# A change to a kernel

A Trainium2 kernel in raw Bass. Each change is traced through the code before it is run; then its result is given, and at the end why.

## The inputs

From the reference program:

~~~python
kernel_name = 'mk_flamingo_gated_d1_seqx_r4_d9bd2f'
~~~

The reference program's inputs, by name, type and shape:

~~~text
x: float32 [4, 1024, 256]
ctx_768: float32 [4, 154, 192]
g_xattn: float32 [1]
g_ffn: float32 [1]
L0_xattn_Wq: float32 [256, 1024]
L0_xattn_Wk: float32 [192, 1024]
L0_xattn_Wv: float32 [192, 1024]
L0_xattn_Wo: float32 [1024, 256]
L0_xattn_bo: float32 [256]
L0_ffn_up: float32 [8, 512, 256]
L0_ffn_gate: float32 [8, 512, 256]
L0_ffn_down: float32 [8, 256, 512]
L0_ffn_router: float32 [8, 256]
L0_ffn_w_up_s: float32 [512, 256]
L0_ffn_w_gate_s: float32 [512, 256]
L0_ffn_w_down_s: float32 [256, 512]
~~~

## The kernel

This version passes the check below. Parts that the changes do not touch are left out, as marked.

~~~python
from contextlib import ExitStack
import concourse.bass as bass
from concourse import mybir
P = 128
ALU = mybir.AluOpType
ACT = mybir.ActivationFunctionType
F32 = mybir.dt.float32
F32R = mybir.dt.float32r
I32 = mybir.dt.int32
BF16 = mybir.dt.bfloat16
AX_X = mybir.AxisListType.X
EPS = 1e-5
TILES = 4
BLK = TILES * P
def first(n):
    return isinstance(n, int) and n == 0
def attention(nc, x, ctxT, g_xattn, Wq, Wk, Wv, Wo, bo, x1_dram, xn2_dram):
# ... lines 18 to 31 left out
    with ExitStack() as ctx:
        def sb(name, shape, dt=F32):
            return ctx.enter_context(nc.sbuf_tensor(name, shape, dt))
        def sem(name):
            return ctx.enter_context(nc.semaphore(name))
# ... lines 37 to 95 left out
        def _(sp):
# ... lines 97 to 105 left out
            sp.sem_inc(cx_lo, 1)
# ... lines 107 to 124 left out
            sp.sem_inc(x1_out, 1)
            with sp.Fori(0, B - 1) as b:
# ... lines 127 to 134 left out
        def _(pool):
            pool.sem_inc(xn2_out, 1)
            pool.sem_inc(xn_done, 1)
            pool.sem_inc(xn2_done, 1)
# ... lines 139 to 145 left out
            def apply_ln1(n, k):
                pool.wait_ge(ln1, n + 1)
                pool.wait_ge(xn2_out, 16 * (n - 1) + 1 if not first(n) else 1)
                pool.sem_inc(pool_go, 1)
                for t in range(TILES):
                    pool.tensor_scalar(xn[:, t, :], xw[:, k, t, :], sc[0][:, 3, t:t + 1], sc[0][:, 4, t:t + 1],
                                       ALU.mult, ALU.add).then_inc(xn_done, 1)
            def add_bias(n, k):
                pool.wait_ge(xn_done, 4 * n + 5)
                pool.tensor_tensor(xw[:, k], xw[:, k], tbo[:, :].unsqueeze(1).broadcast_to([P, TILES, D]),
                                   ALU.add).then_inc(xb_done, 1)
            def apply_ln2(n, k, last):
# ... lines 158 to 160 left out
                pool.sem_inc(pool_go, 1)
                for t in range(TILES):
                    i = pool.tensor_scalar(xn[:, t, :], xw[:, k, t, :], sc[1][:, 3, t:t + 1], sc[1][:, 4, t:t + 1],
                                           ALU.mult, ALU.add)
# ... lines 165 to 189 left out
            with pool.Fori(0, B - 1) as b:
# ... lines 191 to 195 left out
        def _(act):
            act.sem_inc(exp_done, 4)
            def weight_high(i):
                _, w, p, m, stage = WEIGHTS[i]
                act.wait_ge(w_in[i], 16)
                act.copy(w[0][:, :, :].rearrange("p k n -> p (k n)"), stage[0:p]).then_inc(w_hi, 1)
            def xt_high(n, c):
                act.wait_ge(xt_done, 2 * n + c + 1)
                act.copy(xT[0][:, c, :], ps[:, BQ, :]).then_inc(xt_hi, 1)
            def q_high(n, p):
                act.wait_ge(q_done, 8 * n + p + 1)
                act.copy(qT[0][:, p % 4, :], ps[:, BQ, :]).then_inc(q_hi, 1)
# ... lines 208 to 216 left out
            def pt_high(n, p, c):
                act.wait_ge(t_done, 3 * (8 * n + p) + c + 5)
                act.copy(pT[0][0:CH[c][1], c, :], ps[0:CH[c][1], BT + (3 * p + c) % 2, :]).then_inc(pt_hi, 1)
            def o_high(n, p):
                act.wait_ge(pv_done, 8 * n + p + 1)
                act.copy(oT[0][:, p, :], ps[:, BV, :]).then_inc(o_hi, 1)
            def cx_high(b):
                act.wait_ge(kv_done, 8 * b + 1)
                act.wait_ge(cx_in, 48 * b + 48)
                act.copy(cx[0][:, :, :], cx_raw[:, :, :]).then_inc(cx_hi, 1)
# ... lines 227 to 233 left out
            def v_high(b, j):
                r, c = V_PARTS[j]
                act.wait_ge(kv_done, 8 * b + j + 6)
                act.copy(vst[0][r, :, c], ps[r, BT + j, :].rearrange("p (a d) -> p a d", d=DH)).then_inc(kv_hi, 1)
            def step(n, b, k, p, last):
                change = k == 1 and not last
                ahead = (n, p + 2) if p < 6 else (n + 1, 0) if p == 7 and not last else None
                if p < 7:
                    exps(n, p + 1, 3)
                pt_high(n, p, 0)
                if p == 6 and not last:
                    xt_high(n + 1, 1)
                if ahead:
                    exps(*ahead, 0)
                if p == 6 and change:
                    k_high(b + 1, 0)
                if p == 4:
                    o_high(n, p - 1)
                pt_high(n, p, 1)
                if p >= 1 and p != 4:
                    o_high(n, p - 1)
                if ahead:
                    exps(*ahead, 1)
                if p == 6 and change:
                    k_high(b + 1, 1)
                if p < 4:
                    q_high(n, p + 4)
                if p > 5 and not last:
                    q_high(n + 1, p - 6)
                pt_high(n, p, 2)
                if ahead:
                    exps(*ahead, 2)
                if p == 5 and not last:
                    xt_high(n + 1, 0)
                if p == 4 and change:
                    cx_high(b + 1)
                if p == 6 and change:
                    k_high(b + 1, 2)
                    k_high(b + 1, 3)
            def blk(n, b, k, last):
                for p in range(2, PAIRS):
                    step(n, b, k, p, last)
# ... lines 276 to 288 left out
                for p in range(2):
                    step(n + 1, b + k, 1 - k, p, False)
# ... lines 291 to 311 left out
            step(0, 0, 0, 0, False)
            weight_high(4)
            step(0, 0, 0, 1, False)
            with act.Fori(0, B - 1) as b:
# ... lines 316 to 320 left out
        def _(dve):
            def low(out, src, hi, done):
                dve.tensor_tensor(out, src, hi.bitcast(F32), ALU.subtract).then_inc(done, 1)
            dve.sem_inc(x1_done, 4)
            dve.sem_inc(o_lo, 1)
            dve.sem_inc(pt_lo, 2)
# ... lines 327 to 334 left out
            def scale_link(which, base, i, done):
# ... lines 336 to 338 left out
                if i == 0:
                    dve.sem_inc(dve_go, 1)
                    for t in range(TILES):
                        r = dve.bn_aggr(mv[which][:, t, :], st[which][:, t, :])
                elif i == 1:
                    r = dve.tensor_scalar(s[:, 0, :], v, EPS, None, ALU.add)
                elif i == 2:
                    r = dve.tensor_scalar(s[:, 1, :].bitcast(I32), s[:, 0, :].bitcast(I32), -0.5, float(0x5f3759df),
                                          ALU.mult, ALU.add)
# ... lines 348 to 353 left out
                else:
                    out = s[:, 1 if step_ < NEWTON - 1 else 3, :]
                    r = dve.scalar_tensor_tensor(out, s[:, 2, :], 1.5, s[:, 1, :], ALU.add, ALU.mult)
# ... lines 357 to 411 left out
            def residual(n, k, t):
# ... lines 413 to 415 left out
                dve.scalar_tensor_tensor(xw[:, k, t, :], ps[:, BT + t, 0:D], tg[:, 0:1], xw[:, k, t, :],
                                         ALU.mult, ALU.add).then_inc(x1_done, 1)
            def step(n, b, k, p, last):
# ... lines 419 to 473 left out
            def blk(n, b, k, last):
                for p in range(2, PAIRS):
                    step(n, b, k, p, last)
                if last:
                    o_low(n, 7)
                    dve.sem_inc(chain, STAT)
# ... lines 480 to 502 left out
                for p in range(2):
                    step(n + 1, b + k, 1 - k, p, False)
# ... lines 505 to 510 left out
            dve.sem_inc(chain, STAT)
# ... lines 512 to 531 left out
            step(0, 0, 0, 0, False)
            weight_low(4)
            step(0, 0, 0, 1, False)
            with dve.Fori(0, B - 1) as b:
# ... lines 536 to 540 left out
        def _(pe):
# ... lines 542 to 637 left out
            def step(n, b, k, p, last):
                change = k == 1 and not last
                here, nxt = (n, b, k), (n + 1, b + k, 1 - k)
                ahead = (*here, p + 2) if p < 6 else (*nxt, 0) if p == 7 and not last else None
                if ahead:
                    scores(*ahead, 0)
                if p == 6 and change:
                    project_k(b + 1, 0, n)
                transpose_p(*here, p, 0)
                if p == 6 and not last:
                    transposes(n + 1, 1)
                early = p == 4
                if p >= 1:
                    values(*here, p - 1, 1)
                if early:
                    values(*here, p - 1, 2)
                if ahead:
                    scores(*ahead, 1)
                if p == 6 and change:
                    project_k(b + 1, 1, n)
                transpose_p(*here, p, 1)
                if p >= 1 and not early:
                    values(*here, p - 1, 2)
                if ahead:
                    scores(*ahead, 2)
                if p == 6 and change:
                    project_k(b + 1, 2, n)
                if p < 4:
                    project_q(*here, p + 4)
                if p > 5 and not last:
                    project_q(*nxt, p - 6)
                transpose_p(*here, p, 2)
                if ahead:
                    scores(*ahead, 3)
                if p == 6 and change:
                    project_k(b + 1, 3, n)
                if p == 5 and not last:
                    transposes(n + 1, 0)
                values(*here, p, 0)
            def blk(n, b, k, last):
                nxt = (n + 1, b + k, 1 - k)
                for p in range(2, PAIRS):
                    step(n, b, k, p, last)
# ... lines 681 to 698 left out
                for p in range(2):
                    step(*nxt, p, False)
            pe.sem_inc(kv_done, 1)
            pe.sem_inc(t_done, 4)
# ... lines 703 to 719 left out
            for p in range(2):
                step(0, 0, 0, p, False)
            with pe.Fori(0, B - 1) as b:
# ... lines 723 to 726 left out
def feed_forward(nc, comb, x1_dram, g_ffn, gateT, upT, downT, routerT, gate_sT, up_sT, down_sT, out):
    T, D2 = comb.shape
    D = D2 // 2
    E, _, H = gateT.shape
    NC, HC = D // P, H // P
    NT = T // P
    NB = T // BLK
    ST = NT + E - 1
    SC = ST + 3
# ... lines 736 to 738 left out
    with ExitStack() as outer:
# ... lines 740 to 743 left out
        slot_token = outer.enter_context(nc.sbuf_tensor("slot_token", [P, SC], I32))
        tile_expert = outer.enter_context(nc.sbuf_tensor("tile_expert", [P, SC], I32))
        shared_and_route(nc, comb, x1_dram, g_ffn, gateT, upT, downT, routerT, gate_sT, up_sT, down_sT,
                         Wv, ident, tg, slot_token, tile_expert, OOB)
        routed_experts(nc, comb, W, ident, tg, slot_token, tile_expert, out, E, EW, H, T, ST)
def shared_and_route(nc, comb, x1_dram, g_ffn, gateT, upT, downT, routerT, gate_sT, up_sT, down_sT,
                     Wv, ident, tg, slot_token, tile_expert, OOB):
    T, D = comb.shape[0], comb.shape[1] // 2
    E, _, H = gateT.shape
    NC, HC, NT, NB = D // P, H // P, T // P, T // BLK
    SC = slot_token.shape[1]
    with ExitStack() as ctx:
        def sb(name, shape, dt=F32):
            return ctx.enter_context(nc.sbuf_tensor(name, shape, dt))
        def sem(name):
            return ctx.enter_context(nc.semaphore(name))
# ... lines 760 to 779 left out
        before = sb("before", [P, P], BF16)
# ... lines 781 to 818 left out
        def load_expert(eng, e, w_in):
            for j, w in enumerate((gateT, upT)):
                eng.dma_start(Wv[:, e, 0:2 * NC * H].rearrange("p (k j h) -> p k j h", k=NC, j=2)[:, :, j, :],
                              w[e].rearrange("(k p) h -> p k h", p=P)).then_inc(w_in, 16)
            eng.dma_start(Wv[:, e, 2 * NC * H:3 * NC * H].rearrange("p (k c) -> p k c", k=HC),
                          downT[e].rearrange("(k p) c -> p k c", p=P)).then_inc(w_in, 16)
        @block.sync
        def _(sp):
# ... lines 827 to 833 left out
            with sp.Fori(0, NB // 2 - 1) as i:
# ... lines 835 to 849 left out
            with sp.Fori(0, NB // 2 - 1) as i:
# ... lines 851 to 857 left out
        def _(pool):
            pool.sem_inc(h_lo, 2)
# ... lines 860 to 882 left out
            with pool.Fori(0, NB) as n:
# ... lines 884 to 888 left out
        def _(act):
            act.wait_ge(g_in, 16)
            act.activation(tg[:, :], gate[:, :], ACT.Tanh).then_inc(tg_done, 1)
            def rows_high(i, k):
                for c in range(NC):
                    act.wait_ge(xt_ps, 4 * i + 2 * k + c + 1)
                    if c == 0:
                        act.copy(xT[:, 0, bass.ds(i * (2 * BLK) + k * BLK, BLK)], ps[:, 2 * k, :])\
                           .then_inc(x_kept[0], 1)
                    act.copy(xs[0][:, k, c, :], ps[:, 2 * k + c, :]).then_inc(xs_hi, 1)
            def weight_high(j):
                w = (wg, wu, wd)[j]
                act.wait_ge(sh_in, 48)
                act.copy(w[0][:, :, :].rearrange("p k n -> p (k n)"), stage[:, j * 1024:(j + 1) * 1024])\
                   .then_inc(sh_hi, 1)
            def logits_out(i, k):
                act.wait_ge(lt_ps, 2 * i + k + 1)
                act.copy(lt[:, k, :], ps[0:E, LT + k, :]).then_inc(lt_sb, 1)
            def x_high(n, k):
                act.copy(xs[0][:, k], xT[:, :, bass.ds(n * BLK, BLK)]).then_inc(xs_hi, 1)
            rows_high(0, 0)
            with act.Fori(0, NB // 2 - 1) as i:
# ... lines 911 to 925 left out
            def high(n, j):
                act.wait_ge(h_done, 4 * n + j + 1)
                act.copy(hT[0][:, j, :], hf[:, j % 2, :]).then_inc(h_hi, 1)
# ... lines 929 to 945 left out
            with act.Fori(1, NB // 2 - 1) as i:
# ... lines 947 to 951 left out
        def _(dve):
# ... lines 953 to 957 left out
            dve.sem_inc(base_done, 4)
# ... lines 959 to 962 left out
            def rows_low(i, k):
# ... lines 964 to 967 left out
                dve.tensor_copy(xT[:, 1, bass.ds(i * (2 * BLK) + k * BLK, BLK)], ps[:, 2 * k + 1, :])\
# ... lines 969 to 975 left out
            def x_low(n, k):
                dve.wait_ge(xs_hi, n + 2 * NB + 1)
                dve.tensor_tensor(xs[1][:, k], xT[:, :, bass.ds(n * BLK, BLK)], xs[0][:, k].bitcast(F32),
                                  ALU.subtract).then_inc(xs_lo, 1)
            rows_low(0, 0)
            with dve.Fori(0, NB // 2 - 1) as i:
# ... lines 982 to 993 left out
            def add_base(n, i, k):
                dve.wait_ge(x1_in[k], 16 * i + 16)
                for t in range(TILES):
                    dve.wait_ge(y_done, 4 * n + t + 1)
                    dve.scalar_tensor_tensor(base[:, k, t, :], ps[:, 4 + t, 0:D], tg[:, 0:1], base[:, k, t, :],
                                             ALU.mult, ALU.add).then_inc(base_done, 1)
            dve.wait_ge(consts, 7)
            link(dve.tensor_scalar(desc[:, :], count[:, 0:E], -1.0, float(E), ALU.mult, ALU.add))
# ... lines 1002 to 1023 left out
            link(dve.tensor_reduce(tiles_of[:, :], cmpn[:, :, :], AX_X, ALU.add))
            link(dve.tensor_tensor(prod[:, :, :], upto[:, :, :], bc(tiles_of[:, :], 1, [P, E, E]), ALU.mult))
            link(dve.tensor_reduce(end[:, :], prod[:, :, :], AX_X, ALU.add))
# ... lines 1027 to 1029 left out
            link(dve.tensor_reduce(et[:, :], cmp[:, :, :], AX_X, ALU.add))
# ... lines 1031 to 1033 left out
            link(dve.scalar_tensor_tensor(pick[:, :, :], bc(first[:, :], 1, [P, NT, E]), float(P), rank,
                                          ALU.mult, ALU.add))
            link(dve.tensor_tensor(pick[:, :, :], pick[:, :, :], onehot[:, 0:NT, :], ALU.mult))
            link(dve.tensor_reduce(slot[:, :], pick[:, :, :], AX_X, ALU.add))
# ... lines 1038 to 1060 left out
            dve.scalar_tensor_tensor(tab[:, 1, :], ps[:, TAB, SC:2 * SC], float(P), tab[:, 0, :],
                                     ALU.mult, ALU.add).then_inc(table_read, 1)
            dve.wait_ge(table_read, 1)
            link(dve.tensor_scalar(tab[:, 2, :], tab[:, 0, :], 0.0, OOB, ALU.is_equal, ALU.mult))
            dve.scalar_tensor_tensor(slot_token[:, :], tab[:, 1, :], -1.0, tab[:, 2, :], ALU.add, ALU.add)\
# ... lines 1066 to 1081 left out
            with dve.Fori(1, NB // 2 - 1) as i:
# ... lines 1083 to 1087 left out
        def _(pe):
# ... lines 1089 to 1108 left out
            def logit_rows(i, k):
                pe.wait_ge(lt_sb, 2 * i + k + 1)
                for t in range(TILES):
                    r = pe.matmul(ps[:, LOG, bass.ds(i * (2 * TILES * E) + (k * TILES + t) * E, E)],
# ... lines 1113 to 1134 left out
            with pe.Fori(0, NB // 2 - 1) as i:
# ... lines 1136 to 1141 left out
            transposes(NB // 2 - 1, 1)
            for k in range(2):
                block_logits(NB // 2 - 1, k)
            logit_rows(NB // 2 - 1, 0)
            logit_rows(NB // 2 - 1, 1).then_inc(logits, 1)
            pe.wait_ge(sh_lo, 2)
            gate_up(0, 0, 0)
            pe.wait_ge(onehot_done, 1)
            pe.matmul(ps[:, RANK, 0:(NT + 1) * E], before[:, :], onehot[:, :, :].rearrange("p i e -> p (i e)"),
                      start=True, stop=False)
            for i in range(NT):
                r = pe.matmul(ps[:, RANK, (i + 1) * E:(NT + 1) * E].rearrange("p (i e) -> p i e", e=E), ones[:, :],
                              onehot[:, i, :].unsqueeze(1).broadcast_to([P, NT - i, E]),
                              start=False, stop=i == NT - 1)
            r.then_inc(rank_done, 1)
            gate_up(0, 0, 1)
            pe.wait_ge(sh_lo, 3)
            pe.wait_ge(rank_read, 1)
            def slot_table():
                pe.wait_ge(place_done, 4)
                for i in range(NT):
                    r = pe.matmul(ps[:, TAB, 0:2 * SC], row1[:, i, :], colv[:, i, :], start=i == 0,
                                  stop=i == NT - 1)
                r.then_inc(table_done, 1)
                pe.wait_ge(table_read, 1)
            def blk(n, k, last, table=False):
                down(n, 0)
                pe.wait_ge(h_done, 4 * n + 1)
                gate_up(n, k, 2)
                down(n, 1)
                pe.wait_ge(h_done, 4 * n + 2)
                gate_up(n, k, 3)
                down(n, 2)
                if not last:
                    pe.wait_ge(h_done, 4 * n + 3)
                    if table:
                        slot_table()
                    gate_up(n + 1, 1 - k, 0)
                down(n, 3)
                if not last:
                    pe.wait_ge(h_done, 4 * n + 4)
                    gate_up(n + 1, 1 - k, 1)
            blk(0, 0, False)
            blk(1, 1, False, table=True)
            with pe.Fori(1, NB // 2 - 1) as i:
                blk(2 * i, 0, False)
                blk(2 * i + 1, 1, False)
            blk(NB - 2, 0, False)
            blk(NB - 1, 1, True)
def routed_experts(nc, comb, W, ident, tg, slot_token, tile_expert, out, E, EW, H, T, ST):
    D = comb.shape[1] // 2
    NC, HC = D // P, H // P
    RING = LOOP = 4
    GU = NC * H
    assert (ST - 3) % LOOP == 0 and HC * D == GU
    with ExitStack() as ctx:
        def sb(name, shape, dt=F32):
            return ctx.enter_context(nc.sbuf_tensor(name, shape, dt))
        def sem(name):
            return ctx.enter_context(nc.semaphore(name))
        rows = [sb(f"rows{i}", [P, 2 * D]) for i in range(RING)]
        gidx = [sb(f"gidx{i}", [P, 1], I32) for i in range(2)]
        sidx = [sb(f"sidx{i}", [P, 1], I32) for i in range(2)]
        w3 = [sb(f"w3_{s}", [P, 2, 2, GU], F32R) for s in ("hi", "lo")]
        wd3 = [sb(f"wd3_{s}", [P, LOOP, GU], F32R) for s in ("hi", "lo")]
        xT = [sb(f"xT3_{s}", [P, 2, NC * P], F32R) for s in ("hi", "lo")]
        sg = sb("sg3", [P, 2, H])
        h = sb("h3", [P, H])
        hT = [sb(f"hT3_{s}", [P, HC * P], F32R) for s in ("hi", "lo")]
        og = [sb(f"og{i}", [P, D]) for i in range(2)]
        ps = ctx.enter_context(nc.psum_tensor("ps3", [P, 8, 512], F32))
        XB, HB, YB = 4, 5, 6
        cleared = sem("cleared")
        g_idx = sem("g_idx"); s_idx = sem("s_idx"); issue = sem("issue")
        rows_in = [sem(f"rows_in{i}") for i in range(RING)]
        out_sent = [sem(f"out_sent{i}") for i in range(2)]
        w3_hi = [sem(f"w3_hi{m}") for m in range(3)]; w3_lo = [sem(f"w3_lo{m}") for m in range(3)]
        xt_ps = sem("xt3_ps"); xt_hi = sem("xt3_hi"); xt_lo = sem("xt3_lo")
        gate_done = sem("gate3"); up_done = sem("up3"); silu_done = sem("silu3"); h_done = sem("h3_done")
        ht_ps = sem("ht3_ps"); ht_hi = sem("ht3_hi"); ht_lo = sem("ht3_lo"); y_done = sem("y3")
        og_done = sem("og3")
        block = ctx.enter_context(nc.Block())
        def steps(eng, step):
            step(0, 1)
            step(0, 2)
            with eng.Fori(0, (ST - 3) // LOOP) as j:
                for r in range(3, 3 + LOOP):
                    step(j, r)
        END = ((ST - 3) // LOOP, 2)
        def expert_at(eng, j, r):
            e = eng.value_load(tile_expert[0:1, bass.ds(j * LOOP + r, 1)], min_val=0, max_val=E - 1)
            return eng.snap(e * EW)
        def raw(at, m):
            if m == 2:
                return W[:, bass.ds(at + 2 * GU, GU)]
            return W[:, bass.ds(at, 2 * GU)].rearrange("p (c m h) -> p c m h", c=NC, m=2)[:, :, m, :]
        def part(s, r, m):
            return wd3[s][:, r % LOOP] if m == 2 else w3[s][:, r % 2, m].rearrange("p (c h) -> p c h", c=NC)
        @block.gpsimd
        def _(pool):
# ... lines 1242 to 1254 stand in the diff
                                        bass.IndirectOffsetOnAxis(gidx[r % 2][:, 0:1], 0),
# ... lines 1256 to 1266 stand in the diff
                pool.indirect_dma_start(out, bass.IndirectOffsetOnAxis(sidx[r % 2][:, 0:1], 0), og[r % 2][:, :],
                                        None, bounds_check=last_token, oob_is_err=False)\
                    .then_inc(out_sent[r % 2], 16)
            def down_low(j, r):
                at = expert_at(pool, j, r)
                pool.wait_ge(w3_hi[2], j * LOOP + r + 1)
                pool.tensor_tensor(part(1, r, 2), raw(at, 2), part(0, r, 2).bitcast(F32),
                                   ALU.subtract).then_inc(w3_lo[2], 1)
            for i in range(RING):
                pool.memset(rows[i][:, :], 0.0).then_inc(cleared, 1)
            pool.wait_ge(cleared, RING)
            for i in range(3):
                gather(0, i)
            def step(j, r):
                down_low(j, r)
                gather(j, r + 2)
                if r >= 2:
                    scatter(j, r - 2)
            down_low(0, 0)
            steps(pool, step)
            scatter(END[0] - 1, END[1] - 1 + LOOP)
            scatter(*END)
            for k in range(2):
# ... lines 1290 to 1295 stand in the diff
                    act.wait_ge((gate_done, up_done)[m], i - 1)
                if m == 2 and r >= LOOP:
                    act.wait_ge(y_done, i - 3)
                act.copy(part(0, r, m), raw(at, m)).then_inc(w3_hi[m], 1)
            def rows_high(j, r):
                act.wait_ge(xt_ps, j * LOOP + r + 1)
                act.copy(xT[0][:, r % 2, :], ps[:, XB, 0:NC * P]).then_inc(xt_hi, 1)
            def silu(j, r):
                i = j * LOOP + r
                act.wait_ge(gate_done, i + 1)
                if r >= 2:
                    act.wait_ge(h_done, i - 1)
                act.activation(sg[:, r % 2, :], ps[:, 2 * (r % 2), :], ACT.Silu).then_inc(silu_done, 1)
            def h_high(j, r):
                act.wait_ge(ht_ps, j * LOOP + r + 1)
                act.copy(hT[0][:, :], ps[:, HB, :]).then_inc(ht_hi, 1)
# ... lines 1312 to 1330 stand in the diff
                dve.wait_ge(w3_hi[m], j * LOOP + r + 1)
                dve.tensor_tensor(part(1, r, m), raw(at, m), part(0, r, m).bitcast(F32),
                                  ALU.subtract).then_inc(w3_lo[m], 1)
            def rows_low(j, r):
                dve.wait_ge(xt_hi, j * LOOP + r + 1)
                dve.tensor_tensor(xT[1][:, r % 2, :], ps[:, XB, 0:NC * P], xT[0][:, r % 2, :].bitcast(F32),
                                  ALU.subtract).then_inc(xt_lo, 1)
            def gated(j, r):
                i = j * LOOP + r
                dve.wait_ge(silu_done, i + 1)
                dve.wait_ge(up_done, i + 1)
                dve.tensor_tensor(h[:, :], ps[:, 2 * (r % 2) + 1, :], sg[:, r % 2, :], ALU.mult).then_inc(h_done, 1)
            def h_low(j, r):
                dve.wait_ge(ht_hi, j * LOOP + r + 1)
                dve.tensor_tensor(hT[1][:, :], ps[:, HB, :], hT[0][:, :].bitcast(F32), ALU.subtract)\
                   .then_inc(ht_lo, 1)
            def add(j, r):
                if r >= 2:
                    dve.wait_ge(out_sent[r % 2], 16 * (j * (LOOP // 2) + r // 2))
                dve.wait_ge(y_done, j * LOOP + r + 1)
                dve.scalar_tensor_tensor(og[r % 2][:, :], ps[:, YB + r % 2, 0:D], tg[:, 0:1],
# ... lines 1352 to 1371 stand in the diff
        def _(pe):
            def mm3(out, parts):
                n = 3 * len(parts)
                i = 0
                for a, b in parts:
                    for u, v in ((a[0], b[0]), (a[0], b[1]), (a[1], b[0])):
                        k = pe.matmul(out, u, v, start=i == 0, stop=i == n - 1)
                        i += 1
                return k
            def transposes(j, r):
                pe.wait_ge(rows_in[r % RING], 16 * (j * (LOOP // RING) + r // RING + 1))
                if r >= 1:
                    pe.wait_ge(xt_lo, j * LOOP + r)
                for c in range(NC):
                    k = pe.transpose(ps[:, XB, c * P:(c + 1) * P], rows[r % RING][:, c * P:(c + 1) * P], ident[:, :])
                k.then_inc(xt_ps, 1)
            def product(j, r, m, done):
                pe.wait_ge(w3_lo[m], j * LOOP + r + 1)
                mm3(ps[:, 2 * (r % 2) + m, :],
                    [([v[:, r % 2, c * P:(c + 1) * P] for v in xT], [v[:, r % 2, m, c * H:(c + 1) * H] for v in w3])
                     for c in range(NC)]).then_inc(done, 1)
            def h_transposes(j, r):
                i = j * LOOP + r
                pe.wait_ge(h_done, i + 1)
                if r >= 1:
                    pe.wait_ge(ht_lo, i)
                for c in range(HC):
                    k = pe.transpose(ps[:, HB, c * P:(c + 1) * P], h[:, c * P:(c + 1) * P], ident[:, :])
                k.then_inc(ht_ps, 1)
            def down(j, r):
                i = j * LOOP + r
                pe.wait_ge(w3_lo[2], i + 1)
                pe.wait_ge(ht_lo, i + 1)
                if r >= 2:
                    pe.wait_ge(og_done, i - 1)
                mm3(ps[:, YB + r % 2, 0:D],
                    [([v[:, c * P:(c + 1) * P] for v in hT], [v[:, r % LOOP, c * D:(c + 1) * D] for v in wd3])
                     for c in range(HC)]).then_inc(y_done, 1)
            def step(j, r):
                i = j * LOOP + r
                pe.wait_ge(xt_lo, i + 1)
                if r >= 2:
                    pe.wait_ge(h_done, i - 1)
                product(j, r, 0, gate_done)
                transposes(j, r + 1)
                if r >= 1:
                    h_transposes(j, r - 1)
                product(j, r, 1, up_done)
                if r >= 1:
                    down(j, r - 1)
            transposes(0, 0)
            step(0, 0)
            steps(pe, step)
            h_transposes(*END)
            down(*END)
def program(nc, ins, out, tokens, dim):
    comb = nc.dram_tensor("comb_dram", (tokens, 2 * dim), F32).ap()
    x1 = nc.dram_tensor("x1_dram", (tokens, dim), F32).ap()
    attention(nc, ins['x'], ins['ctx_768'], ins['g_xattn'], ins['L0_xattn_Wq'], ins['L0_xattn_Wk'],
              ins['L0_xattn_Wv'], ins['L0_xattn_Wo'], ins['L0_xattn_bo'], x1, comb[:, 0:dim])
    feed_forward(nc, comb, x1, ins['g_ffn'], ins['L0_ffn_gate'], ins['L0_ffn_up'], ins['L0_ffn_down'],
                 ins['L0_ffn_router'], ins['L0_ffn_w_gate_s'], ins['L0_ffn_w_up_s'], ins['L0_ffn_w_down_s'], out)
_INS = {
    'x': None, 'ctx_768': (0, 2, 1), 'g_xattn': None, 'g_ffn': None,
    'L0_xattn_Wq': None, 'L0_xattn_Wk': None, 'L0_xattn_Wv': None, 'L0_xattn_Wo': None, 'L0_xattn_bo': None,
    'L0_ffn_up': (0, 2, 1), 'L0_ffn_gate': (0, 2, 1), 'L0_ffn_down': (0, 2, 1), 'L0_ffn_router': (1, 0),
    'L0_ffn_w_up_s': (1, 0), 'L0_ffn_w_gate_s': (1, 0), 'L0_ffn_w_down_s': (1, 0),
}
def kernel(**inputs):
    import numpy as _np
    import concourse.bacc as _bacc
    from concourse import mybir as _mybir
    from concourse.bass_utils import run_bass_kernel_spmd as _run
    nc = _bacc.Bacc("TRN2", target_bir_lowering=False, num_devices=1)
    arrays, args = {}, {}
    for name, order in _INS.items():
        a = _np.asarray(inputs[name])
        a = _np.ascontiguousarray(a if order is None else a.transpose(order))
        arrays[f"in_{name}_dram"] = a
        args[name] = nc.dram_tensor(f"in_{name}_dram", a.shape, _mybir.dt.from_np(a.dtype),
                                    kind="ExternalInput").ap()
    shape = inputs['x'].shape
    tokens, dim = shape[0] * shape[1], shape[2]
    out = nc.dram_tensor("out_0_dram", (tokens, dim), _mybir.dt.float32, kind="ExternalOutput").ap()
    program(nc, args, out, tokens, dim)
    r = _run(nc, [arrays], core_ids=[0])
    return r.results[0]["out_0_dram"].reshape(shape)
~~~

## The check

Each version is built for the chip and then run in the instruction-level simulator with its race detector on. The run must end, and the outputs must be finite and agree with the reference within bounds. A version can fail by a data race, a semaphore race, a deadlock, NaN or inf, wrong values, a read of memory that it has not written, or a refusal by the build. The simulator fills memory that was never written with NaN and refuses most reads of bytes that still belong to an earlier tile. The race detector takes semaphore waits and drains, with what follows from them, as order. Queue order serves between TensorE's matmuls and transposes, except in the row-tile case below; on another engine it does not order a compute instruction's write after an earlier compute instruction's read, whatever the distance. It also counts as data races, when nothing orders them, two engines on one PSUM bank and 32-partition quadrant, reads included; two matmuls from different row tiles of one tiling mode into one bank and quadrant; and two Pool instructions in which different Q7 cores both read or both write the same 16 partitions, the cores being counted from each operand's start partition. A wait on an engine's compute instruction covers its earlier compute instructions. Most reads of SBUF or PSUM bytes last written under another tensor's name are refused, padding included.

## Change 1, to the kernel above

~~~diff
--- before.py
+++ after.py
@@ -1242,13 +1242,8 @@
             last_token = pool.to_reg(T - 1)
             def gather(j, r):
                 i = j * LOOP + r
-                col = i if isinstance(i, int) else pool.snap(i)
                 if r >= RING:
                     pool.wait_ge(og_done, i - 3)
-                if r >= 2:
-                    pool.wait_ge(rows_in[(r - 2) % RING], 16 * (j * (LOOP // RING) + (r - 2) // RING + 1))
-                    pool.sem_inc(issue, 1)
-                pool.tensor_copy(gidx[r % 2][:, :], slot_token[:, bass.ds(col, 1)]).then_inc(g_idx, 1)
                 pool.wait_ge(g_idx, i + 1)
                 pool.sem_inc(issue, 1)
                 pool.indirect_dma_start(rows[r % RING][:, :], None, comb,
@@ -1256,11 +1251,6 @@
                                         bounds_check=last_token, oob_is_err=False).then_inc(rows_in[r % RING], 16)
             def scatter(j, r):
                 i = j * LOOP + r
-                col = i if isinstance(i, int) else pool.snap(i)
-                if r >= 2:
-                    pool.wait_ge(out_sent[r % 2], 16 * (j * (LOOP // 2) + r // 2))
-                    pool.sem_inc(issue, 1)
-                pool.tensor_copy(sidx[r % 2][:, :], slot_token[:, bass.ds(col, 1)]).then_inc(s_idx, 1)
                 pool.wait_ge(s_idx, i + 1)
                 pool.wait_ge(og_done, i + 1)
                 pool.sem_inc(issue, 1)
@@ -1290,6 +1280,16 @@
                 pool.wait_ge(out_sent[k], 16 * ((ST + 1 - k) // 2))
         @block.scalar
         def _(act):
+            def gather_index(j, r):
+                i = j * LOOP + r
+                if r >= 2:
+                    act.wait_ge(rows_in[(r - 2) % RING], 16 * (j * (LOOP // RING) + (r - 2) // RING + 1))
+                act.copy(gidx[r % 2][:, :], slot_token[:, bass.ds(i, 1)]).then_inc(g_idx, 1)
+            def scatter_index(j, r):
+                i = j * LOOP + r
+                if r >= 2:
+                    act.wait_ge(out_sent[r % 2], 16 * (j * (LOOP // 2) + r // 2))
+                act.copy(sidx[r % 2][:, :], slot_token[:, bass.ds(i, 1)]).then_inc(s_idx, 1)
             def weights_high(at, j, r, m):
                 i = j * LOOP + r
                 if m < 2 and r >= 2:
@@ -1312,19 +1312,27 @@
             def step(j, r):
                 at = expert_at(act, j, r + 1)
                 weights_high(at, j, r + 1, 0)
+                if r >= 1:
+                    gather_index(j, r + 2)
+                if r >= 2:
+                    scatter_index(j, r - 2)
                 silu(j, r)
                 rows_high(j, r + 1)
                 if r >= 1:
                     h_high(j, r - 1)
                 weights_high(at, j, r + 1, 1)
                 weights_high(at, j, r + 1, 2)
+            for i in range(3):
+                gather_index(0, i)
             at = expert_at(act, 0, 0)
             for m in range(3):
                 weights_high(at, 0, 0, m)
             rows_high(0, 0)
             step(0, 0)
             steps(act, step)
+            scatter_index(END[0] - 1, END[1] - 1 + LOOP)
             h_high(*END)
+            scatter_index(*END)
         @block.vector
         def _(dve):
             def weights_low(at, j, r, m):
@@ -1352,20 +1360,21 @@
                                          rows[r % RING][:, D:2 * D], ALU.mult, ALU.add).then_inc(og_done, 1)
             def step(j, r):
                 at = expert_at(dve, j, r + 1)
+                if r >= 2:
+                    add(j, r - 2)
                 weights_low(at, j, r + 1, 0)
                 rows_low(j, r + 1)
                 if r >= 1:
                     h_low(j, r - 1)
                 gated(j, r)
                 weights_low(at, j, r + 1, 1)
-                if r >= 1:
-                    add(j, r - 1)
             at = expert_at(dve, 0, 0)
             for m in range(2):
                 weights_low(at, 0, 0, m)
             rows_low(0, 0)
             step(0, 0)
             steps(dve, step)
+            add(END[0] - 1, END[1] - 1 + LOOP)
             h_low(*END)
             add(*END)
         @block.tensor
~~~

### Trace

**Step 1. The diff, hunk by hunk.**
- Pool `gather`: loses its index copy into `gidx[r % 2]`, the wait on `rows_in[(r - 2) % RING]` and an `issue` increment.
- Pool `scatter`: loses its copy into `sidx[r % 2]`, the wait on `out_sent[r % 2]` and an `issue` increment.
- ACT: gains `gather_index` and `scatter_index`, which write `gidx`, `sidx` and increment `g_idx`, `s_idx`.
- ACT `step`: calls them with `r + 2` and `r - 2`; a prologue of three and two tail calls are added.
- DVE `step`: `add(j, r - 1)` at the end becomes `add(j, r - 2)` near the start; one tail `add` is added. It touches `og`, `out_sent`, `y_done`, `og_done`.

**Step 2. Does each index get written once, in order?** The ACT prologue writes gather indices 0, 1, 2. Step (0,1) writes 3, (0,2) writes 4, loop steps r = 3..6 write 4j+5 to 4j+8. Pool gathers run 0..2, then `gather(j, r + 2)` over the same steps. `pool.wait_ge(g_idx, i + 1)` therefore meets exactly its own copy. The last gather is index ST+1, inside `SC = ST + 3` columns. Scatter indices: 0 at (0,2), 4j+1 to 4j+4 in the loop, then ST-2 and ST-1 at the tail; Pool's scatters match.

**Step 3. Is the ACT copy legal and exact?** `act.copy(gidx[r % 2][:, :], slot_token[:, bass.ds(i, 1)])` is I32 to I32, SBUF to SBUF. The Trainium skill's ScalarE page gives FP32 internal compute; token numbers stay far below 2^24. The value of `OOB` is in left-out lines; it was already added by an fp32 DVE operation when `slot_token` was made. `tile_expert`, from the same earlier phase, is already read by ACT. Nothing fails on the printed lines.

**Step 4. Is `gidx` reused safely?** `gather_index(j, r + 2)` waits `rows_in[r % 4]` for gather i, the previous user of that slot. At (0,3): copy 5 waits `rows_in[3] >= 16`, gather 3 landed, `gidx[1]` is free. At (1,4): copy 10 waits `rows_in[0] >= 48`, and gathers 0, 4, 8 give 48. In the loop `r + 2` is at least 5, so `if r >= 2` always holds. The DMA has finished with its index column before the overwrite.

**Step 5. Can the new waits close a cycle?** ACT step i waits gather i, issued in Pool step i-2, which needs `og_done >= i - 3`, given by `add(i-4)` in DVE step i-2. That needs `down(i-4)` in PE step i-3. Pool step i-2 also needs `w3_hi[2] >= i - 1`, from ACT step i-3. All lie earlier. In the prologue, copy 2 needs only gather 0, which needs copy 0. At the tail, `scatter_index(*END)` needs scatter ST-3, in Pool step ST-1. No cycle appears.

**Step 6. Is the DVE move a pure reordering?** Old step i ended with add(i-1); new step i+1 begins with add(i-1). The instruction order is nearly the same. The Python argument is not: in the loop the old calls were `add(j, 2)` to `add(j, 5)`, the new ones are `add(j, 1)` to `add(j, 4)`. The body has

`if r >= 2: dve.wait_ge(out_sent[r % 2], 16 * (j * (LOOP // 2) + r // 2))`

At (j, 3) the call is `add(j, 1)`, so the wait is not emitted. For j = 0 this is tile 1, the first user of `og[1]`, and no wait is needed. For j = 1 it is tile 5, which rewrites `og[1]` after tile 3. The old code reached tile 5 as `add(0, 5)` and waited `out_sent[1] >= 32`. The wait has vanished.

**Step 7. Does something else order add(5) after scatter 3's read of `og[1]`?** Scatter 3 is issued in Pool step 5, after `down_low` 5 and gather 7. DVE at the start of step 7 has these in its past:
- `y_done >= 6`, down(5): needs `w3_lo[2] >= 6`, that is Pool's `down_low` 5, which precedes scatter 3.
- `rows_low(7)` in DVE step 6: needs gather 7, also before scatter 3 in Pool's program.
- ACT step 6, through `w3_hi`: its `scatter_index(0, 4)` waits `out_sent[0] >= 32`, scatters 0 and 2. ACT step 5's `scatter_index(0, 3)` waits `out_sent[1] >= 16`, scatter 1 only.
- DVE's own last wait on `out_sent[1]` is in `add(0, 3)`, `>= 16`, scatter 1.

None includes completion of scatter 3. Its DMA reads `og[1]` while `scalar_tensor_tensor(og[1], ...)` may write it. The DMA page ties landing to the full semaphore increment, and nobody has waited for that.

**Step 8. Does `sidx` share the hole?** `scatter_index(j, r - 2)` at r = 3 is `scatter_index(j, 1)`, again with no wait. For j = 1 it writes `sidx[1]` for tile 5 while scatter 3 uses it. The old Pool copy also skipped its wait here. It was covered because `gather(1, 5)`, earlier in the same Pool step, waited `og_done >= 6`, and tile 5's add had waited for scatter 3. ACT has no such wait: `gather_index(1, 5)` waits only for gather 7, issued before scatter 3. Its other waits, such as `gate_done >= 7`, lead to PE step 6's product 0, hence DVE step 5's `weights_low` and add(3), which waited only for scatter 1. So `sidx[1]` is open too.

**Step 9. Does j = 1 run?** The trip count is (ST - 3)/4 with ST = NT + E - 1. The earlier block loop `Fori(1, NB // 2 - 1)`, with blocks 0, 1 before it, at least one trip of two blocks, and two blocks after it, needs NB of at least 6, so NT is at least 24. ST is then at least 16 and, with the assert, the loop has at least four trips. Both holes recur on every trip with j >= 1.

**Step 10. Semaphore counts on `out_sent`.** With scatter 3 and 5 possibly both in flight on `out_sent[1]`, the next wait is `16 * (2 + 1) = 48` for tile 7, which needs all of scatters 1, 3 and 5. No intermediate 32 is waited on, so no ambiguous wait arises here. `rows_in` waits are likewise full sums, and `issue` has no waiter in the printed lines.

**Step 11. Weighing.** The order and counts of the moved copies hold, and no deadlock was found. The fault is that shifting the call index to r - 2 brings r = 1 into the rolled loop, where the compile-time guard drops the `out_sent[1]` wait. Two unordered pairs follow from trip j = 1 on: ACT's `sidx[1]` write and DVE's `og[1]` write, each against scatter 3. A detector that here counts only waits and drains, with what follows from them, as order should report them whatever the timing, before any wrong row is compared. The forecast is a data race.

Verdict before the run: it fails with a data race (chance of passing: 4 in 100).

### Result

The version failed with a data race.

~~~text
RaceCondition: Single-core race (core 0)
WRITE(sidx1) without proper synchronization with prior op READ(sidx1) that updates out_sent1 to 32, but this WRITE only waited on out_sent1 >= 16.
Prior Instruction I-7972 :  PL DMACopy out=[dt.float32@out_0_dram_set:[[256, 4096], [1, 256]]] in=[dt.float32@og1_set:[[256, 128], [1, 256]], dt.int32@sidx1_set:[[1, 128], [1, 1]], R[Pool_val_4095_7775]] queue=qPoolDynamic mode=Copy oob_is_err=False cce_op=AluOpType.bypass single_packet=False ant_dge_precooked=False  update:S[out_sent1]+=16
Current Instruction I-8216 : ACT TensorCopy out=[dt.int32@sidx1_set:[[1, 128], [1, 1]]] in=[dt.int32@slot_token_set:R[Activation_tmp_8221][[42, 128], [1, 1]]]  update:S[s_idx]++1
~~~

## Trying a fix

Step 8 found it: `sidx1` is rewritten by I-8216, covered only to `out_sent1 >= 16`, while scatter 3 (I-7972) brings 32. Step 6 names `og1`'s twin. Both guards must admit r = 1, which only the rolled loop passes; r = 0 needs no wait.

~~~diff
--- before.py
+++ after.py
@@ -1288,5 +1288,5 @@
             def scatter_index(j, r):
                 i = j * LOOP + r
-                if r >= 2:
+                if r >= 1:
                     act.wait_ge(out_sent[r % 2], 16 * (j * (LOOP // 2) + r // 2))
                 act.copy(sidx[r % 2][:, :], slot_token[:, bass.ds(i, 1)]).then_inc(s_idx, 1)
@@ -1354,5 +1354,5 @@
                    .then_inc(ht_lo, 1)
             def add(j, r):
-                if r >= 2:
+                if r >= 1:
                     dve.wait_ge(out_sent[r % 2], 16 * (j * (LOOP // 2) + r // 2))
                 dve.wait_ge(y_done, j * LOOP + r + 1)
~~~

At r = 1 the wait becomes 32 * j: 32 at j = 1, which covers scatters 1 and 3. Scatter 3 is issued two steps earlier, so no cycle closes. At j = 0 the count is 0 and passes at once; scatter 1 follows both waits through `s_idx` and `og_done`, so no semaphore race is expected. The remaining risk is a runtime wait for 0 being refused, or a race that the first one hid. Chance of passing: 87 in 100.

The patched version passed the check.

The pass confirms that waits at r = 1 close the fault, and that a runtime wait for 0 at j = 0 is accepted; the patched version was not run on a chip. It cures: both new waits cover the last reader of the buffer they guard, and the change stays whole. The two hunks ran together, so the `add` hunk is not proven alone, though the code calls for it. No other printed guard needs the same mend.

## Why change 1 failed

The check counts waits and drains as order, so a compute instruction's rewrite needs one of them, or what follows from them, to cover the DMA that last read the buffer. Before the change, `og_done >= 6` in `gather(1, 5)` lent that cover through `add(0, 5)`. A chip is exposed too: no ACT wait covers scatter 3 even being issued, so it could take tile 5's indices; the Trainium skill's overview page calls unsynchronised access a real hazard.

The trace in hindsight. Step 8 decided it, and its account of the old `og_done >= 6` cover recounts correctly; step 6 found the dropped guard first, in `add`. Step 11 is loose: it gives the shift to r - 2 as the fault behind both pairs. That holds for `add`, but the scatter call already stood at r - 2 and lost its cover by moving to ACT. Step 7's `og[1]` pair is not in the message and was not run alone; by the code it is real, and the patched version waits there too. Step 3 rested partly on left-out lines for `OOB`; the pass bears out the copy. Step 9's trip count fits the row step of 42 printed for `slot_token`: ST = 39, nine trips.

To carry over. When a call inside a rolled loop is shifted by a tile or moved to another engine, re-evaluate every guard that tests only the Python offset, and for each wait it skips, newly or as before, find what on the engine that now makes the write covers the buffer's last reader.
